# A change to a kernel

A Trainium2 kernel in raw Bass. Each change is traced through the code before it is run; then its result is given, and at the end why.

## The inputs

From the reference program:

~~~python
kernel_name = 'mk_lm_tower_d2_tok_ids512_r4_a0b03f'
~~~

The reference program's inputs, by name, type and shape:

~~~text
x: int32 [4, 512]
itok_BS_0_4999: int32 [4, 512]
fside_BS_numeric_value: float32 [4, 512]
mask_BS_i1_0: int32 [4, 512]
L0_tok_event_table: float32 [5000, 128]
L0_tok_value_table: float32 [1250, 128]
L0_tok_w1: float32 [1, 64]
L0_tok_b1: float32 [64]
L0_tok_w2: float32 [64, 128]
L0_tok_b2: float32 [128]
L0_attn_Wq: float32 [128, 128]
L0_attn_bq: float32 [128]
L0_attn_Wk: float32 [128, 128]
L0_attn_bk: float32 [128]
L0_attn_Wv: float32 [128, 128]
L0_attn_bv: float32 [128]
L0_attn_Wo: float32 [128, 128]
L0_attn_bo: float32 [128]
L0_ffn_Wq: float32 [128, 1024]
L0_ffn_bq: float32 [1024]
L0_ffn_keys: float32 [8, 2, 64, 64]
L0_ffn_w_down: float32 [4096, 128]
L0_ffn_w_up: float32 [4096, 128]
L1_attn_w_q: float32 [128, 512]
L1_attn_w_k: float32 [128, 512]
L1_attn_w_v: float32 [128, 512]
L1_attn_w_out: float32 [512, 128]
L1_attn_b_out: float32 [128]
L1_ffn_gate_weight: float32 [128, 16]
L1_ffn_w1: float32 [16, 128, 128]
L1_ffn_b1: float32 [16, 128]
L1_ffn_w2: float32 [16, 128, 128]
L1_ffn_b2: float32 [16, 128]
~~~

## The kernel

This version passes the check below. Parts that the changes do not touch are left out, as marked.

~~~python
import concourse.bass as bass
from concourse import mybir
from contextlib import ExitStack
# ... lines 4 to 11 stand in the diff
    B, S, D = 4, 512, 128
    TPB = S // P
    NT = B * TPB
    EPS = 1e-5
    HD = tok_w1.shape[0]
    H = 8
# ... lines 18 to 22 left out
    NK, TOP = 64, 8
    HK = H * TOP
    NU, NV = 128, 32
# ... lines 26 to 31 stand in the diff
    EMB = (0, 4, 5, 6)
    VD, VP = GP - 1, GP + 1
    LOGITS = (0, 1, 6)
    GATED = 9
    with ExitStack() as ctx:
        def sb(name, shape, dt=F32):
            return ctx.enter_context(nc.sbuf_tensor(name, shape, dt))
        def sem(name):
            return ctx.enter_context(nc.semaphore(name))
        bank = [ctx.enter_context(nc.psum_tensor(f"bank{i}", [P, 512], F32))[:, :] for i in range(2)]
# ... lines 42 to 47 stand in the diff
        mhalf = sb("mhalf", [P, TPB * H])
        phalf = sb("phalf", [P, TPB * H])
        def h_tile(t):
            return h[:, ds(t * D, D)]
        stats = sb("stats", [P, TPB, 6])
        mv = sb("mv", [P, TPB, 2])
        veps = sb("veps", [P, TPB])
        rstd = sb("rstd", [P, TPB])
        xn = sb("xn", [P, TPB, D])
        xnT = sb("xnT", [P, S])
# ... lines 58 to 67 left out
        wd_t = sb("wd", [P, NV * P])
        wu_t = sb("wu", [P, NV * D])
        wd = wd_t[:].rearrange("p (v u) -> p v u", v=NV)
# ... lines 71 to 74 left out
            def sb(self, name, shape, dt=F32):
                return self.stack.enter_context(nc.sbuf_tensor(name, shape, dt))
# ... lines 77 to 92 left out
        idx_v = sb("idx_v", [P, NT], I32)
        mask_i = sb("mask_i", [P, NT], I32)
        mask_f = sb("mask_f", [P, NT])
# ... lines 96 to 107 left out
        q4 = qkv0[:, :, 0:D].rearrange("p j (h d) -> p j h d", h=H)
        k4 = qkv0[:, :, D:2 * D].rearrange("p j (h d) -> p j h d", h=H)
        qa = q_aug[:].rearrange("p (j h) a -> p j h a", j=TPB)
# ... lines 111 to 157 stand in the diff
        wo1 = sD.sb("wo1", [P, H, D])
        wq1 = wd_t[:, 0:1024]
# ... lines 160 to 171 left out
        rmax = sE.sb("rmax", [P, 2, NT])
# ... lines 173 to 180 left out
        consts, v_zero = sem("consts_ready"), sem("v0_cleared")
# ... lines 182 to 186 left out
        class LN:
            def __init__(self, n):
                self.var = sem(n + "_var_ready")
                self.rstd = sem(n + "_rstd_ready")
                self.xn = sem(n + "_xn_ready")
                self.ps = sem(n + "_xnT_in_psum")
                self.sb = sem(n + "_xnT_in_sbuf")
        lnB, lnC, lnD, lnE = LN("lnB"), LN("lnC"), LN("lnD"), LN("lnE")
        class ATT:
            def __init__(self, n, mem, oT, group, scale):
                self.mem, self.oT, self.group, self.scale = mem, oT, group, scale
# ... lines 198 to 209 left out
                self.add = sem(n + "_h_added")
        a0, a1 = ATT("a0", mB, oT0, HPG, 1.0), ATT("a1", mD, oT1, 1, DH1 ** -0.5)
        qkv_ps, qkv_sb = sem("qkv_in_psum"), sem("qkv_in_sbuf")
        squares, dev_rdy, k_aug_rdy = sem("squares"), sem("q_centred"), sem("k_aug_ready")
        sig2, sigma, nf, enf, aug = sem("q_var"), sem("q_sigma"), sem("q_nf"), sem("q_exp_nf"), sem("aug_ready")
# ... lines 215 to 228 stand in the diff
        hid_ps, hid_sb, y_ps, y_add, b2_ps = sem("hid_in_psum"), sem("hid_ready"), sem("y_in_psum"), sem("y_added"), sem("b2_in_psum")
        seq_done = sem("sequence_done")
# ... lines 231 to 233 left out
        def _(sp):
# ... lines 235 to 253 left out
            sp.wait_ge(a0.add, B)
            sp.dma_start(vals_t[:, 0:1024], pk_wqT).then_inc(ld_pk, 16)
            sp.dma_start(vals_t[:, 1024:2048], pk_keys).then_inc(ld_pk, 16)
            sp.wait_ge(relu_rdy, NT * NV // IG)
# ... lines 258 to 260 left out
            sp.wait_ge(ffn_add, NT)
# ... lines 262 to 270 left out
        def _(pool):
# ... lines 272 to 276 left out
            nc.gpsimd.affine_select(out=ident[:], in_=ident[:], compare_op=ALU.not_equal, fill=1.0, base=0,
                                    pattern=[[-1, P]], channel_multiplier=1).then_inc(consts, 1)
            def gather(b):
                for t in range(b * TPB, (b + 1) * TPB):
                    for rows, idx, table in ((ev_rows, idx_e, event_table), (vv_rows, idx_v, value_table)):
                        nc.gpsimd.indirect_dma_start(
                            out=rows[:, t * D:(t + 1) * D], out_offset=None, in_=table,
                            in_offset=bass.IndirectOffsetOnAxis(ap=idx[:, t:t + 1].bitcast(U32), axis=0)).then_inc(gath[b], 16)
# ... lines 285 to 287 left out
            def rstd_step(ln, i, n):
                pool.wait_ge(ln.var, i + 1)
                nc.gpsimd.tensor_tensor(rstd[:, 0:n], veps[:, 0:n], mhalf[:, 0:n], ALU.pow).then_inc(ln.rstd, 1)
            def normalise(a, b):
                m = a.mem
                for s in range(UNITS):
# ... lines 294 to 296 left out
                    nc.gpsimd.tensor_tensor(m.en[:, s % 3, :], m.e[:, s % 3, :],
                                            m.rrec[:, s % 4:s % 4 + 1].to_broadcast([P, S]),
                                            ALU.mult).then_inc(a.nr, 1)
            def powers0(b):
                rstd_step(lnB, b, TPB)
                if isinstance(b, int) and b == 0:
# ... lines 303 to 308 left out
            with pool.Fori(0, B - 1) as b:
                normalise(a0, b)
# ... lines 311 to 359 stand in the diff
                rstd_step(lnD, b + 1, TPB)
            normalise(a1, B - 1)
            with pool.Fori(0, B) as b:
                rstd_step(lnE, b, TPB)
        @block.scalar
        def _(act):
            def copy_xnT(ln, i, n=S, src=None, dst=None):
                act.wait_ge(ln.ps, i + 1)
                nc.scalar.copy(xnT[:, 0:n] if dst is None else dst,
                               bank[7][:, 0:n]).then_inc(ln.sb, 1)
            def attention(a, b, next_ln=None):
# ... lines 371 to 385 left out
                def outT(g):
                    act.wait_ge(a.pv, b * UNITS + TPB * a.group * (g + 1))
                    nc.scalar.copy(a.oT[:, g, :], bank[4 + g % 2]).then_inc(a.ots, 1)
# ... lines 389 to 399 left out
            for b in range(B):
                nc.scalar.activation(tanhT[0:HD, b * S:(b + 1) * S], num_b[:, b * S:(b + 1) * S], ACT.Tanh,
                                     bias=b1c[:, 0:1], scale=w1c[:, 0:1]).then_inc(tanh_done, 1)
            def heads0(b):
# ... lines 404 to 411 left out
                nc.scalar.copy(k_st[:, :, :, 0, :].bitcast(F32R), k_aug[:].unsqueeze(2).to_broadcast([P, TPB * H, 2, AUG])).then_inc(st_hi, 1)
# ... lines 413 to 417 left out
                for n in range(H):
                    act.wait_ge(augT_ps, b * 2 * H + n + 1)
                    nc.scalar.copy(mB.kT[:, 0, n, :], bank[n % 4][:, :]).then_inc(augT_act, 1)
                    if n == 3:
                        act.wait_ge(nf, b + 1)
                        nc.scalar.activation(st0[:, 6], st0[:, 5], ACT.Exp, scale=-1.0).then_inc(enf, 1)
                act.wait_ge(aug, b + 1)
                nc.scalar.copy(q_st[:, :, 0:2, :].bitcast(F32R), q_aug[:].unsqueeze(2).to_broadcast([P, TPB * H, 2, AUG])).then_inc(st_hi, 1)
                for n in range(0, H, 2):
                    act.wait_ge(augT_ps, b * 2 * H + H + n + 1)
                    nc.scalar.copy(mB.qT[:, n, :], bank[n % 4][:, :]).then_inc(augT_act, 1)
            copy_xnT(lnB, 0)
            heads0(0)
            with act.Fori(0, B - 1) as b:
                attention(a0, b, lnB)
                heads0(b + 1)
            attention(a0, B - 1)
# ... lines 435 to 486 stand in the diff
                    if c >= 2:
                        act.wait_ge(vals_pool, t * VP + c)
# ... lines 489 to 519 stand in the diff
                    src = bank[n % 4][:, :]
                    if n < H:
                        nc.scalar.mul(mD.qT[:, n, :], src, a1.scale).then_inc(p1_hi, 1)
                    elif n < 2 * H:
                        nc.scalar.copy(mD.kT[:, 0, n - H, :], src).then_inc(p1_hi, 1)
                    else:
                        nc.scalar.copy(mD.v[:, n - 2 * H, :, 0:DH1],
                                       src.rearrange("p (h d) -> p h d", h=H)).then_inc(p1_hi, 1)
            copy_xnT(lnD, 0)
            heads1(0)
            with act.Fori(0, B - 1) as b:
# ... lines 531 to 533 left out
            for b in range(B):
                act.wait_ge(lnE.ps, b + 1)
                nc.scalar.copy(xnT[:], bank[7][:, :])
                nc.scalar.copy(xnT_all[:, b * S:(b + 1) * S], bank[7][:, :]).then_inc(lnE.sb, 1)
# ... lines 538 to 547 left out
            def keep_y0(e):
                act.wait_ge(y_ps, e + 1)
                nc.scalar.copy(y0[:, e, :], bank[2 + e % 2]).then_inc(y0_sb, 1)
            gelu(0, 0)
            act.wait_ge(affT_ps, 1)
            nc.scalar.copy(affT, bank[7][:, :]).then_inc(affT_sb, 1)
            for e in range(1, NE):
                gelu(0, e)
                keep_y0(e - 1)
                if e == GATED + 1:
                    act.wait_ge(gN_ps, 1)
                    nc.scalar.copy(gN, bank[6][:, :]).then_inc(gN_rdy, 1)
# ... lines 560 to 564 left out
        def _(dve):
            V = nc.vector
            def ln_stats(ln, first, n):
                for j in range(n):
                    V.bn_stats(stats[:, j, :], h_tile(first + j))
                dve.drain()
                for j in range(n):
                    V.bn_aggr(mv[:, j, :], stats[:, j, :])
                dve.drain()
                V.tensor_scalar(veps[:, 0:n], mv[:, 0:n, 1], EPS, None, ALU.add).then_inc(ln.var, 1)
            def ln_scale(ln, i, first, n):
                if ln is lnE and i:
                    dve.wait_ge(ln.ps, i)
                dve.wait_ge(ln.rstd, i + 1)
                for j in range(n):
                    last = V.tensor_scalar(xn[:, j, :], h_tile(first + j), mv[:, j, 0:1], rstd[:, j:j + 1],
                                           ALU.subtract, ALU.mult)
                last.then_inc(ln.xn, 1)
            def layer_norm(ln, i, first, n):
                ln_stats(ln, first, n)
                ln_scale(ln, i, first, n)
            def attention(a, b, next_ln=None):
# ... lines 587 to 596 left out
                def expT_lo(s):
                    hd, j = s // TPB, s % TPB
                    dve.wait_ge(a.hi, b * UNITS + s + 1)
                    part = m.eT[:, hd % 2, :, :, j * P:(j + 1) * P]
# ... lines 601 to 625 left out
            def embed(b):
                span = slice(b * S, (b + 1) * S)
# ... lines 628 to 636 left out
            def heads0(b, before=None):
# ... lines 638 to 680 left out
                V.tensor_tensor(st0[:, 5], st0[:, 3], st0[:, 4], ALU.mult).then_inc(nf, 1)
# ... lines 682 to 690 left out
                V.tensor_tensor(qa[:, :, :, 0:DH0], q4, wide(10), ALU.mult)
# ... lines 692 to 694 left out
                V.tensor_tensor(q_st[:, :, 2:4, :].bitcast(F32R), q_aug[:].unsqueeze(2).to_broadcast([P, TPB * H, 2, AUG]),
                                q_st[:, :, 0:2, :], ALU.subtract).then_inc(st_lo, 1)
# ... lines 697 to 700 left out
            layer_norm(lnB, 0, 0, TPB)
            heads0(0)
            with dve.Fori(0, B - 1) as b:
                attention(a0, b, lnB)
                heads0(b + 1, b)
            attention(a0, B - 1)
            residual(a0, B - 1)
# ... lines 708 to 723 stand in the diff
                dve.drain()
                V.tensor_tensor(pe_[:], b8[:], b8[:, :, 0:1].to_broadcast([P, H, TOP]),
                                ALU.subtract).then_inc(best, 1)
# ... lines 727 to 841 stand in the diff
                for n in range(2 * H + TPB):
                    if n == 2 * H and before is not None:
                        residual(a1, before)
                    dve.wait_ge(p1_hi, b * (2 * H + TPB) + n + 1)
                    src = bank[n % 4][:, :]
                    if n < H:
                        half = mD.qT[DH1:P, n, :]
                        V.scalar_tensor_tensor(half, src[DH1:P, :], a1.scale, half.bitcast(F32),
                                               ALU.mult, ALU.subtract).then_inc(p1_lo, 1)
                    elif n < 2 * H:
                        V.tensor_tensor(mD.kT[:, 1, n - H, :], src, mD.kT[:, 0, n - H, :].bitcast(F32),
                                        ALU.subtract).then_inc(p1_lo, 1)
                    else:
                        part = mD.v[:, n - 2 * H, :, :]
                        V.tensor_tensor(part[:, :, DH1:P], src.rearrange("p (h d) -> p h d", h=H),
                                        part[:, :, 0:DH1].bitcast(F32), ALU.subtract).then_inc(p1_lo, 1)
            layer_norm(lnD, 0, 0, TPB)
# ... lines 859 to 874 left out
            V.tensor_tensor(l3, l3, rmax[:, 0].unsqueeze(2).to_broadcast([P, NT, NE]),
                            ALU.subtract).then_inc(lg_exp_in, 1)
# ... lines 877 to 881 left out
            V.tensor_tensor(aff.rearrange("p j b e -> p (j b) e")[:, :, 0:NE], l3,
                            rmax[:, 1].unsqueeze(2).to_broadcast([P, NT, NE]), ALU.mult).then_inc(aff_rdy, 1)
            dve.wait_ge(affT_sb, 1)
            for r in range(CAP // 8):
                src = work if r else affT
# ... lines 887 to 928 left out
        def _(pe):
            mm, tp = nc.tensor.matmul, nc.tensor.transpose
            def transpose_xn(ln, i, n=TPB):
                pe.wait_ge(ln.xn, i + 1)
                for j in range(n):
                    last = tp(bank[7][:, j * P:(j + 1) * P], xn[:, j, :], ident[:])
                last.then_inc(ln.ps, 1)
# ... lines 936 to 967 left out
            def project(a, b, wo, bo):
                pe.wait_ge(a.ots, b * a.groups + a.groups)
                for j in range(TPB):
                    dst = bank[6][:, j * D:(j + 1) * D]
# ... lines 972 to 990 left out
            def heads0(b, before=None):
                pe.wait_ge(lnB.sb, b + 1)
                for j in range(TPB):
                    mm(bank[j][:, 0:3 * D], xnT[:, j * P:(j + 1) * P], wqkv0[:], start=True, stop=True).then_inc(qkv_ps, 1)
# ... lines 995 to 997 left out
                for n in range(2 * H):
# ... lines 999 to 1005 left out
                    for j in range(TPB):
                        row = j * H + n % H
                        src = q_st[:, row, :, :].rearrange("p q a -> p (q a)") if n >= H else \
# ... lines 1009 to 1016 left out
            with pe.Fori(0, B - 1) as b:
# ... lines 1018 to 1021 left out
            pe.wait_ge(bq_b, 1)
            pe.wait_ge(ld_pk, 48)
            for k, lhs in enumerate((wqT_s, bqb_s)):
                for q in range(2):
                    for n in range(H // 2):
                        hd = q * (H // 2) + n
                        last = mm(bank[2 * k + q][:, n * P:(n + 1) * P], lhs[:, hd, :], keys_s[:, hd, :],
                                  start=True, stop=True)
# ... lines 1030 to 1109 stand in the diff
                for part in range(2):
                    last = mm(bank[LOGITS[s % 3]][:, :], mD.qT[:, hd, j * P:(j + 1) * P], mD.kT[:, part, hd, :],
                              start=(part == 0), stop=(part == 1))
# ... lines 1113 to 1116 left out
            def heads1(b, before=None):
                pe.wait_ge(lnD.sb, b + 1)
                for n in range(2 * H + TPB):
                    if n == 2 * H and before is not None:
# ... lines 1121 to 1123 left out
                    if n < 2 * H:
                        w = (wq1, wk1)[n // H][:, (n % H) * P:(n % H + 1) * P]
                        last = mm(bank[n % 4][:, :], w, xnT[:], start=True, stop=True)
# ... lines 1127 to 1192 left out
def kernel(**inputs):
# ... lines 1194 to 1197 left out
    P, H, NK = 128, 8, 64
# ... lines 1199 to 1246 left out
~~~

## The check

Each version is built for the chip and then run in the instruction-level simulator with its race detector on. The run must end, and the outputs must be finite and agree with the reference within bounds. A version can fail by a data race, a semaphore race, a deadlock, NaN or inf, wrong values, a read of memory that it has not written, or a refusal by the build. The simulator fills memory that was never written with NaN and refuses most reads of bytes that still belong to an earlier tile.

## Change 1, to the kernel above

~~~diff
--- before.py
+++ after.py
@@ -4,8 +4,8 @@
 def tower(nc, x_idx, val_idx, num_rows, mask_idx, event_table, value_table, tok_w1, tok_b1, tok_w2b2,
           a0_wqkv, a0_bqkv, a0_wo, a0_bo, pk_wqT, pk_bq, pk_keys, pk_down, pk_up,
           a1_wq, a1_wk, a1_wv, a1_wo, a1_bo, moe_gate, moe_w1, moe_b1, moe_w2, moe_b2, out):
-    F32, BF16, F32R = mybir.dt.float32, mybir.dt.bfloat16, mybir.dt.float32r
-    I32, U32 = mybir.dt.int32, mybir.dt.uint32
+    F32, F16, F32R = mybir.dt.float32, mybir.dt.float16, mybir.dt.float32r
+    I32, U32, U16 = mybir.dt.int32, mybir.dt.uint32, mybir.dt.uint16
     ALU, ACT, AX = mybir.AluOpType, mybir.ActivationFunctionType, mybir.AxisListType
     ds = bass.ds
     P = 128
@@ -26,6 +26,9 @@
     HALF = P // 2
     GT = 16
     GP = HALF // GT
+    T2 = HALF // 2
+    P_UNIT = 1024.0
+    NG = NV // 4
     IG = 4
     NE, CAP = 16, S // 16 * 2
     EP = 32
@@ -42,6 +45,7 @@
         quad = ctx.enter_context(nc.psum_tensor("quad", [P, 4, 512], F32))
         bank += [quad[:, i, :] for i in range(4)]
         bank += [ctx.enter_context(nc.psum_tensor(f"bank{i}", [P, 512], F32))[:, :] for i in (6, 7)]
+        uvpT16 = bank[7].bitcast(F16)[:, 256:256 + 4 * P].rearrange("p (n t) -> p n t", n=4)
         h = sb("h", [P, NT * D])
         ident = sb("ident", [P, P])
         ones = sb("ones", [P, P])
@@ -111,47 +115,47 @@
         ka = k_aug[:].rearrange("p (j h) a -> p j h a", j=TPB)
         sB.close()
         sC = Scope()
-        relu_in = sC.sb("relu_in", [P, NV, P])
+        relu_in_t = sC.sb("relu_in", [P, 2, NV, P])
         vals_t = sC.sb("vals", [P, NV * P])
         vals = vals_t[:].rearrange("p (v t) -> p v t", v=NV)
-        one_u_t = sC.sb("one_u", [P, NU, HALF], BF16)
-        iota_u_t = sC.sb("iota_u", [P, NU, HALF], BF16)
-        one_u, iota_u = one_u_t[:], iota_u_t[:]
-        one_v = sC.sb("one_v", [P, NV, HALF], BF16)
-        w_v = sC.sb("w_v", [P, 3, 2, NV, HALF], BF16)
-        iota8 = sC.sb("iota8", [P, 1, TOP])
+        one_u = sC.sb("one_u", [P, T2, NU, 2], F16)
+        one_v = sC.sb("one_v", [P, T2, NV, 2], F16)
+        w_v = sC.sb("w_v", [P, T2, 2, 2, NV, 2], F16)
+        iota_u = sC.sb("iota_u", [P, NU, 2], F16)
+        iota8 = sC.sb("iota8", [P, TOP, HK], F16)
+        ident16 = sC.sb("ident16", [P, P], F16)
         wqT_s = vals_t[:, 0:1024].rearrange("p (h d) -> p h d", h=H)
         keys_s = vals_t[:, 1024:2048].rearrange("p (h n) -> p h n", h=H)
         bqb_s = vals_t[:, 2048:3072].rearrange("p (h t) -> p h t", h=H)
         keyw = sC.sb("keyw", [P, H * P])
-        keyb = sC.sb("keyb", [1, 2, H * P], F32R)
-        ones_r = sC.sb("ones_r", [1, P], F32R)
-        sc = sC.sb("sc", [P, H, 2, NK])
+        keyb = sC.sb("keyb", [P, H * P], F32R)
+        ones_r = sC.sb("ones_r", [P, P], F32R)
+        sc = sC.sb("sc", [P, 2, H, 2, NK])
         m8 = sC.sb("m8", [P, H, 2, TOP])
         i8 = sC.sb("i8", [P, H, 2, TOP], U32)
-        i8f = sC.sb("i8f", [P, H, TOP])
+        i8e = sC.sb("i8e", [P, 2, TOP, H, TOP], F16)
         g_sb = sC.sb("g_sb", [P, 3, GT * NV])
         pair_s = sC.sb("pair_s", [P, H, TOP, TOP])
         b8 = sC.sb("b8", [P, H, TOP])
-        bi = sC.sb("bi", [P, H, TOP], U32)
-        bab = sC.sb("bab", [P, 2, HK], U32)
-        ext = sC.sb("ext", [P, 2, HK, TOP])
-        ij = sC.sb("ij", [P, 2, HK])
-        jhi = sC.sb("jhi", [P, HK])
-        uvp = sC.sb("uvp", [P, 3, 2, HK])
+        bi = sC.sb("bi", [P, H, TOP], U16)
+        bab = sC.sb("bab", [P, 2, HK], U16)
+        ext = sC.sb("ext", [P, 2, TOP, HK], F16)
+        ij = sC.sb("ij", [P, 2, HK], F16)
+        jhi = sC.sb("jhi", [P, HK], F16)
+        uvp = sC.sb("uvp", [P, 4, 2, HK], F16)
+        p32 = sC.sb("p32", [P, HK])
         pe_ = sC.sb("pe_", [P, H, TOP])
         pz = sC.sb("pz", [P, 2, H])
-        uT = sC.sb("uT", [P, HALF], BF16)
-        vT = sC.sb("vT", [P, HALF], BF16)
-        pT = sC.sb("pT", [P, HALF])
-        pres = sC.sb("pres", [P, 2, HALF])
-        psp = sC.sb("psp", [P, 3, HALF], BF16)
+        uv = sC.sb("uv", [P, 2, 2, HALF], F16)
+        psp = sC.sb("psp", [P, 2, T2, 2, 2, 2], F16)
         sC.close()
-        def weigh_args(c, k, bank_copy):
+        def weigh_args(t, c, k, weights):
             tok = slice(c * GT + k * GT // 2, c * GT + (k + 1) * GT // 2)
             return (vals.rearrange("p v (q t) -> p v q t", q=2)[:, :, :, tok],
-                    relu_in[:].rearrange("p v (q t) -> p v q t", q=2)[:, :, :, tok],
-                    bank_copy.rearrange("p (t q v) -> p v q t", q=2, v=NV), ALU.mult)
+                    relu_in_t[:, t % 2].rearrange("p v (q t) -> p v q t", q=2)[:, :, :, tok],
+                    weights.rearrange("p (t q v) -> p v q t", q=2, v=NV), ALU.mult)
+        def xnT_tile(t):
+            return xnT[:, (t % TPB) * P:(t % TPB + 1) * P]
         sD = Scope()
         mD = AttentionMemory("a1", sD, 2)
         oT1 = sD.sb("oT1", [P, H, S])
@@ -215,14 +219,13 @@
         st_hi, st_lo, v0_hi, v0_lo = sem("stack_hi"), sem("stack_lo"), sem("v0_hi"), sem("v0_lo")
         augT_ps, augT_act, augT_dve = sem("augT_in_psum"), sem("augT_by_act"), sem("augT_by_dve")
         p1_ps, p1_hi, p1_lo = sem("proj1_in_psum"), sem("proj1_hi"), sem("proj1_lo")
-        bq_b, kw_ps, kw_sb = sem("bq_spread"), sem("keyw_in_psum"), sem("keyw_in_sbuf")
-        sc_ps, sc_sb, best, pexp, uvp_rdy = sem("scores_in_psum"), sem("scores_in_sbuf"), sem("best_ready"), sem("pexp"), sem("uvp_ready")
+        bq_b, kw_ps, kw_sb, kb_lo = sem("bq_spread"), sem("keyw_in_psum"), sem("keyw_in_sbuf"), sem("keyb_lo")
+        kb_zero = sem("keyb_cleared")
+        sc_ps, sc_sb, idx_rdy, i8e_rdy = sem("scores_in_psum"), sem("scores_in_sbuf"), sem("first_indices"), sem("indices_expanded")
+        best, pexp, uvp_rdy = sem("best_ready"), sem("pexp"), sem("uvp_ready")
         uvpT_ps, uvpT_sb, onehot = sem("uvpT_in_psum"), sem("uvpT_in_sbuf"), sem("onehot_ready")
-        g_cp, vals_pool = sem("g_copied"), sem("vals_by_pool")
-        kb_lo, xnT_in = sem("keyb_lo"), sem("xnT_for_inner")
-        i8f_rdy = sem("second_index_as_float")
-        place_rdy, ext_rdy, psp_rdy, w_second = sem("second_place_one_hot"), sem("second_index_picked"), sem("weight_parts_ready"), sem("second_half_weights")
-        g_ps, vals_rdy, in_ps, relu_rdy = sem("g_in_psum"), sem("vals_ready"), sem("inner_in_psum"), sem("relu_ready")
+        g_ps, g_cp, vals_rdy, vals_pool = sem("g_in_psum"), sem("g_copied"), sem("vals_ready"), sem("vals_by_pool")
+        in_ps, relu_rdy = sem("inner_in_psum"), sem("relu_ready")
         ffn_ps, ffn_add = sem("ffn_in_psum"), sem("ffn_added")
         lg_ps, lg_exp_in, lg_exp, aff_rdy = sem("gate_in_psum"), sem("gate_exp_in"), sem("gate_exp"), sem("aff_ready")
         affT_ps, affT_sb, gT_rdy, gN_ps, gN_rdy = sem("affT_in_psum"), sem("affT_in_sbuf"), sem("gT_ready"), sem("gN_in_psum"), sem("gN_ready")
@@ -311,49 +314,24 @@
                 powers0(b + 1)
             normalise(a0, B - 1)
             pool.wait_ge(a0.add, B)
-            nc.gpsimd.iota(iota_u, [[1, NU], [0, HALF]], base=0, channel_multiplier=0,
-                           allow_small_or_imprecise_dtypes=True).then_inc(consts, 1)
-            nc.gpsimd.iota(iota8[:], [[0, 1], [1, TOP]], base=0, channel_multiplier=0,
-                           allow_small_or_imprecise_dtypes=True).then_inc(consts, 1)
-            nc.gpsimd.memset(w_v[:], 0.0)
+            nc.gpsimd.iota(iota_u[:], [[1, NU], [0, 2]], base=0, channel_multiplier=0,
+                           allow_small_or_imprecise_dtypes=True)
+            nc.gpsimd.iota(iota8[:], [[1, TOP], [0, HK]], base=0, channel_multiplier=0,
+                           allow_small_or_imprecise_dtypes=True)
+            nc.gpsimd.tensor_copy(ident16[:], ident[:])
+            nc.gpsimd.memset(psp[:], 0.0)
             nc.gpsimd.memset(ones_r[:].bitcast(F32), 1.0).then_inc(consts, 1)
-            def pick_second(t):
-                pool.wait_ge(i8f_rdy, t + 1)
-                pool.wait_ge(place_rdy, t + 1)
-                nc.gpsimd.tensor_tensor(ext[:, 1].rearrange("p (h k) a -> p h k a", h=H),
-                                        ext[:, 1].rearrange("p (h k) a -> p h k a", h=H),
-                                        i8f[:].unsqueeze(2).to_broadcast([P, H, TOP, TOP]),
-                                        ALU.mult).then_inc(ext_rdy, 1)
-            def weights_second(t):
-                pool.drain()
-                pool.wait_ge(psp_rdy, t + 1)
-                for n in range(2):
-                    tok = slice(n * HALF // 2, (n + 1) * HALF // 2)
-                    for k in range(1, 3):
-                        last = nc.gpsimd.tensor_tensor(w_v[HALF:P, k, 1, :, tok], one_v[HALF:P, :, tok],
-                                                       psp[HALF:P, k, tok].unsqueeze(1).to_broadcast([HALF, NV, HALF // 2]),
-                                                       ALU.mult)
-                    last.then_inc(w_second, 1)
-                pool.drain()
             def weigh_second(t):
                 for n, (c, k, slot) in enumerate(((0, 0, 2), (0, 1, 0), (1, 1, 1), (2, 1, 0), (3, 1, 1))):
                     pool.wait_ge(g_cp, t * VP + n + 1)
-                    nc.gpsimd.tensor_tensor(*weigh_args(c, k, g_sb[:, slot, :])).then_inc(vals_pool, 1)
-            rstd_step(lnC, 0, 1)
-            rstd_step(lnC, 1, 1)
-            rstd_step(lnC, 2, 1)
-            pick_second(0)
-            weights_second(0)
-            with pool.Fori(0, NT - 3) as t:
+                    if n == 0:
+                        pool.wait_ge(relu_rdy, (t + 1) * NG)
+                    nc.gpsimd.tensor_tensor(*weigh_args(t, c, k, g_sb[:, slot, :])).then_inc(vals_pool, 1)
+            rstd_step(lnC, 0, TPB)
+            for t in range(NT):
                 weigh_second(t)
-                pick_second(t + 1)
-                rstd_step(lnC, t + 3, 1)
-                weights_second(t + 1)
-            for t in range(NT - 3, NT - 1):
-                weigh_second(t)
-                pick_second(t + 1)
-                weights_second(t + 1)
-            weigh_second(NT - 1)
+                if t % TPB == 0 and t // TPB + 1 < B:
+                    rstd_step(lnC, t // TPB + 1, TPB)
             rstd_step(lnD, 0, TPB)
             with pool.Fori(0, B - 1) as b:
                 normalise(a1, b)
@@ -435,52 +413,52 @@
             for n in range(2):
                 act.wait_ge(kw_ps, n + 1)
                 nc.scalar.copy(keyw[:, n * 512:(n + 1) * 512], bank[n][:, :]).then_inc(kw_sb, 1)
+            act.wait_ge(kb_zero, 1)
             for n in range(2):
                 act.wait_ge(kw_ps, n + 3)
-                nc.scalar.copy(keyb[:, 0, n * 512:(n + 1) * 512], bank[2 + n][0:1, :]).then_inc(kw_sb, 1)
-            def relu_inner(t):
-                if not (isinstance(t, int) and t == 0):
-                    act.wait_ge(vals_rdy, t * VD)
-                    act.wait_ge(vals_pool, t * VP)
-                for g in range(NV // IG):
-                    act.wait_ge(in_ps, t * (NV // IG) + g + 1)
-                    nc.scalar.activation(relu_in[:, IG * g:IG * g + IG, :],
+                nc.scalar.copy(keyb[0:1, n * 512:(n + 1) * 512], bank[2 + n][0:1, :]).then_inc(kw_sb, 1)
+            def copy_xnT_tile(t):
+                copy_xnT(lnC, t, P, dst=xnT_tile(t))
+            def copy_scores(t):
+                if t >= 2:
+                    act.wait_ge(idx_rdy, t - 1)
+                for q in range(2):
+                    act.wait_ge(sc_ps, t * 2 + q + 1)
+                    nc.scalar.copy(sc[:, t % 2, 4 * q:4 * q + 4].rearrange("p h a n -> p (h a n)"),
+                                   bank[q][:, :]).then_inc(sc_sb, 1)
+            def relu_inner(t, first, last):
+                if first == 0 and t >= 2:
+                    act.wait_ge(vals_rdy, (t - 1) * VD)
+                    act.wait_ge(vals_pool, (t - 1) * VP)
+                for g in range(first, last):
+                    act.wait_ge(in_ps, t * NG + g + 1)
+                    nc.scalar.activation(relu_in_t[:, t % 2, IG * g:IG * g + IG, :],
                                          bank[g % 2][:, :].rearrange("p (v t) -> p v t", v=IG),
-                                         ACT.Relu).then_inc(relu_rdy, 1)
+                                         ACT.Relu, scale=1.0 / P_UNIT).then_inc(relu_rdy, 1)
+            def expand_indices(t):
+                act.wait_ge(idx_rdy, t + 1)
+                if t:
+                    act.wait_ge(uvp_rdy, t)
+                for s in range(2):
+                    last = nc.scalar.copy(i8e[:, s], i8[:, :, s, :].rearrange("p h a -> p a h")
+                                          .unsqueeze(3).to_broadcast([P, TOP, H, TOP]))
+                last.then_inc(i8e_rdy, 1)
             def softmax_exp(t):
                 act.wait_ge(best, t + 1)
                 nc.scalar.activation(pe_[:], pe_[:], ACT.Exp).then_inc(pexp, 1)
-            def xnT_for_inner(t):
-                if not (isinstance(t, int) and t == 0):
-                    act.wait_ge(in_ps, t * (NV // IG))
-                nc.scalar.copy(xnT[:, 0:P], xnT[:, P:2 * P]).then_inc(xnT_in, 1)
-            def copy_xnT_tile(t):
-                copy_xnT(lnC, t, P, dst=xnT[:, P:2 * P])
             def copy_uvpT(t):
                 act.wait_ge(uvpT_ps, t + 1)
-                for dst, c in ((uT, 1), (vT, 2), (pT, 3)):
-                    for q in range(2):
-                        last = nc.scalar.copy(dst[q * HALF:(q + 1) * HALF, :],
-                                              bank[7][q * HALF:(q + 1) * HALF,
-                                                      c * P + q * HALF:c * P + (q + 1) * HALF])
+                if t >= 2:
+                    act.wait_ge(onehot, (t - 1) * GP)
                 for q in range(2):
                     rows = slice(q * HALF, (q + 1) * HALF)
-                    last = nc.scalar.copy(psp[rows, 0], bank[7][rows, 3 * P + q * HALF:3 * P + (q + 1) * HALF])
+                    src = uvpT16[rows, :, q * HALF:(q + 1) * HALF]
+                    nc.scalar.copy(uv[rows, t % 2], src[:, 0:2])
+                    last = nc.scalar.copy(psp[rows, t % 2, :, :, q, :].rearrange("p t k a -> p k t a"),
+                                          src[:, 2:4].rearrange("p k (t a) -> p k t a", a=2))
                 last.then_inc(uvpT_sb, 1)
-            def copy_scores(t):
-                if not (isinstance(t, int) and t == 0):
-                    act.wait_ge(best, t)
-                for q in range(2):
-                    act.wait_ge(sc_ps, t * 2 + q + 1)
-                    nc.scalar.copy(sc[:, 4 * q:4 * q + 4].rearrange("p h a n -> p (h a n)"),
-                                   bank[q][:, :]).then_inc(sc_sb, 1)
-            def second_index(t):
-                act.wait_ge(best, t + 1)
-                if not (isinstance(t, int) and t == 0):
-                    act.wait_ge(ext_rdy, t)
-                nc.scalar.copy(i8f[:], i8[:, :, 1, :]).then_inc(i8f_rdy, 1)
-            def copy_weights(t):
-                for c in range(GP):
+            def copy_weights(t, first, last):
+                for c in range(first, last):
                     act.wait_ge(g_ps, t * GP + c + 1)
                     if c == 0:
                         nc.scalar.copy(g_sb[:, 2, :], quad[:, 0, :]).then_inc(g_cp, 1)
@@ -489,31 +467,35 @@
                     nc.scalar.copy(g_sb[:, c % 2, :], quad[:, 2 * (c % 2) + 1, :]).then_inc(g_cp, 1)
             copy_xnT_tile(0)
             copy_scores(0)
-            act.drain()
-            xnT_for_inner(0)
-            relu_inner(0)
             copy_xnT_tile(1)
+            copy_scores(1)
+            relu_inner(0, 0, NG)
+            expand_indices(0)
             softmax_exp(0)
-            second_index(0)
-            copy_scores(1)
+            copy_xnT_tile(2)
+            copy_scores(2)
             copy_uvpT(0)
-            act.drain()
-            xnT_for_inner(1)
-            with act.Fori(0, NT - 2) as t:
-                copy_weights(t)
-                copy_xnT_tile(t + 2)
-                softmax_exp(t + 1)
-                second_index(t + 1)
-                copy_scores(t + 2)
-                copy_uvpT(t + 1)
-                relu_inner(t + 1)
-                xnT_for_inner(t + 2)
-            copy_weights(NT - 2)
-            softmax_exp(NT - 1)
-            second_index(NT - 1)
-            copy_uvpT(NT - 1)
-            relu_inner(NT - 1)
-            copy_weights(NT - 1)
+            expand_indices(1)
+            softmax_exp(1)
+            copy_uvpT(1)
+            for t in range(NT):
+                copy_weights(t, 0, 2)
+                if t + 3 < NT:
+                    copy_xnT_tile(t + 3)
+                    copy_scores(t + 3)
+                copy_weights(t, 2, GP)
+                if t + 1 < NT:
+                    relu_inner(t + 1, 0, 2)
+                if t + 2 < NT:
+                    expand_indices(t + 2)
+                if t + 1 < NT:
+                    relu_inner(t + 1, 2, 4)
+                if t + 2 < NT:
+                    softmax_exp(t + 2)
+                if t + 1 < NT:
+                    relu_inner(t + 1, 4, NG)
+                if t + 2 < NT:
+                    copy_uvpT(t + 2)
             def heads1(b):
                 for n in range(2 * H + TPB):
                     act.wait_ge(p1_ps, b * (2 * H + TPB) + n + 1)
@@ -708,16 +690,22 @@
             dve.drain()
             dve.wait_ge(ld_pk, 48)
             V.tensor_copy(bqb_s, bq_s[:].unsqueeze(2).to_broadcast([P, H, P])).then_inc(bq_b, 1)
-            def half_max():
+            def half_max(t):
+                dve.wait_ge(sc_sb, 2 * t + 2)
                 for n in range(2 * H):
-                    V.max(m8[:, n // 2, n % 2, :], sc[:, n // 2, n % 2, :])
-                dve.drain()
-            def half_index(q):
+                    V.max(m8[:, n // 2, n % 2, :], sc[:, t % 2, n // 2, n % 2, :])
+                dve.drain()
+            def half_index(t, q):
+                if q == 0 and t:
+                    dve.wait_ge(i8e_rdy, t)
                 for n in range(q * H, q * H + H):
-                    V.max_index(i8[:, n // 2, n % 2, :], m8[:, n // 2, n % 2, :], sc[:, n // 2, n % 2, :])
+                    last = V.max_index(i8[:, n // 2, n % 2, :], m8[:, n // 2, n % 2, :], sc[:, t % 2, n // 2, n % 2, :])
+                if q:
+                    last.then_inc(idx_rdy, 1)
             def pair_scores():
                 V.tensor_tensor(pair_s[:], m8[:, :, 0, :].unsqueeze(3).to_broadcast([P, H, TOP, TOP]),
                                 m8[:, :, 1, :].unsqueeze(2).to_broadcast([P, H, TOP, TOP]), ALU.add)
+                dve.drain()
             def pair_best():
                 for n in range(H):
                     V.max(b8[:, n, :], pair_s[:, n].rearrange("p a b -> p (a b)"))
@@ -727,115 +715,101 @@
                 for n in range(H):
                     V.max_index(bi[:, n, :], b8[:, n, :], pair_s[:, n].rearrange("p a b -> p (a b)"))
                 dve.drain()
-            def expert_numbers(t, ln_tile=None):
-                if ln_tile is not None:
-                    V.bn_stats(stats[:, 0, :], h_tile(ln_tile))
+            def expert_numbers(t):
+                both = [P, 2, HK]
                 flat = bi[:].rearrange("p h k -> p (h k)")
                 V.tensor_scalar(bab[:, 1], flat, TOP - 1, None, ALU.bitwise_and)
                 V.tensor_scalar(bab[:, 0], flat, 3, None, ALU.logical_shift_right)
                 dve.wait_ge(pexp, t + 1)
                 V.tensor_reduce(pz[:, 0], pe_[:], AX.X, ALU.add)
                 dve.drain()
-                for s in (1, 0):
-                    last = V.tensor_tensor(ext[:, s], bab[:, s].unsqueeze(2).to_broadcast([P, HK, TOP]),
-                                           iota8[:].to_broadcast([P, HK, TOP]), ALU.is_equal)
-                    if s:
-                        last.then_inc(place_rdy, 1)
+                V.tensor_tensor(ext[:], bab[:].unsqueeze(2).to_broadcast([P, 2, TOP, HK]),
+                                iota8[:].unsqueeze(1).to_broadcast([P, 2, TOP, HK]), ALU.is_equal)
                 V.reciprocal(pz[:, 1], pz[:, 0])
-                if ln_tile is not None:
-                    V.bn_aggr(mv[:, 0, :], stats[:, 0, :])
-                dve.drain()
-                if ln_tile is not None:
-                    V.tensor_scalar(veps[:, 0:1], mv[:, 0:1, 1], EPS, None, ALU.add).then_inc(lnC.var, 1)
-                V.tensor_tensor(ext[:, 0].rearrange("p (h k) a -> p h k a", h=H),
-                                ext[:, 0].rearrange("p (h k) a -> p h k a", h=H),
-                                i8[:, :, 0, :].unsqueeze(2).to_broadcast([P, H, TOP, TOP]), ALU.mult)
-                V.tensor_tensor(uvp[:, 2].rearrange("p q (h k) -> p q h k", h=H),
-                                pe_[:].unsqueeze(1).to_broadcast([P, 2, H, TOP]),
-                                pz[:, 1].unsqueeze(1).unsqueeze(3).to_broadcast([P, 2, H, TOP]), ALU.mult)
-                dve.drain()
-                V.tensor_reduce(ij[:, 0], ext[:, 0], AX.X, ALU.add)
-                dve.wait_ge(ext_rdy, t + 1)
-                V.tensor_reduce(ij[:, 1], ext[:, 1], AX.X, ALU.add)
+                dve.drain()
+                dve.wait_ge(i8e_rdy, t + 1)
+                V.tensor_tensor(ext[:], ext[:], i8e[:].rearrange("p s a h k -> p s a (h k)"), ALU.mult)
+                V.scalar_tensor_tensor(p32[:].rearrange("p (h k) -> p h k", h=H), pe_[:], P_UNIT,
+                                       pz[:, 1].unsqueeze(2).to_broadcast([P, H, TOP]), ALU.mult, ALU.mult)
+                dve.drain()
+                V.tensor_tensor(ext[:, :, 0:4], ext[:, :, 0:4], ext[:, :, 4:8], ALU.add)
+                if t:
+                    dve.wait_ge(uvpT_ps, t)
+                V.tensor_copy(uvp[:, 2], p32[:].unsqueeze(1).to_broadcast(both))
+                dve.drain()
+                V.tensor_tensor(ext[:, :, 0:2], ext[:, :, 0:2], ext[:, :, 2:4], ALU.add)
+                V.tensor_tensor(uvp[:, 3], p32[:].unsqueeze(1).to_broadcast(both), uvp[:, 2], ALU.subtract)
+                dve.drain()
+                V.tensor_tensor(ij[:], ext[:, :, 0], ext[:, :, 1], ALU.add)
                 dve.drain()
                 V.tensor_scalar(jhi[:], ij[:, 1], float(NV), None, ALU.is_ge)
                 dve.drain()
-                both = [P, 2, HK]
                 V.scalar_tensor_tensor(uvp[:, 0], ij[:, 0:1].to_broadcast(both), 2.0,
                                        jhi[:].unsqueeze(1).to_broadcast(both), ALU.mult, ALU.add)
-                if not (isinstance(t, int) and t == NT - 1):
-                    dve.wait_ge(sc_sb, 2 * (t + 2))
                 V.scalar_tensor_tensor(uvp[:, 1], jhi[:].unsqueeze(1).to_broadcast(both), -float(NV),
                                        ij[:, 1:2].to_broadcast(both), ALU.mult, ALU.add).then_inc(uvp_rdy, 1)
-            def one_hots(t, meanwhile=None):
-                if not (isinstance(t, int) and t == NT - 1):
-                    half_max()
+            def token_pairs(row, n, values):
+                return row.rearrange("p (t a) -> p t a", a=2).unsqueeze(2).to_broadcast([P, n, values, 2])
+            def one_hots(t):
                 dve.wait_ge(uvpT_sb, t + 1)
-                V.tensor_tensor(pres[:, 0], pT[:], psp[:, 0], ALU.subtract)
-                dve.drain()
-                V.tensor_copy(psp[:, 1], pres[:, 0])
-                dve.drain()
-                V.tensor_tensor(psp[:, 2], pres[:, 0], psp[:, 1], ALU.subtract)
-                V.tensor_tensor(one_v[:], iota_u[:, 0:NV, :], vT[:].unsqueeze(1).to_broadcast([P, NV, HALF]),
-                                ALU.is_equal).then_inc(psp_rdy, 1)
-                if meanwhile is not None:
-                    meanwhile()
-                dve.drain()
-                for k in range(3):
-                    for q in range(2 if k == 0 else 1):
-                        rows = slice(q * HALF, (q + 1) * HALF)
-                        V.tensor_tensor(w_v[rows, k, q], one_v[rows],
-                                        psp[rows, k].unsqueeze(1).to_broadcast([HALF, NV, HALF]), ALU.mult)
+                V.tensor_tensor(one_v[:], iota_u[:, 0:NV].unsqueeze(1).to_broadcast([P, T2, NV, 2]),
+                                token_pairs(uv[:, t % 2, 1], T2, NV), ALU.is_equal)
+                dve.drain()
+                V.tensor_tensor(w_v[:].rearrange("p t k q v a -> p t (k q) v a"),
+                                one_v[:].unsqueeze(2).to_broadcast([P, T2, 4, NV, 2]),
+                                psp[:, t % 2].rearrange("p t k q a -> p t (k q) a").unsqueeze(3).to_broadcast([P, T2, 4, NV, 2]),
+                                ALU.mult)
+                n = GT // 2
                 for c in range(GP):
-                    tok = slice(c * GT, (c + 1) * GT)
-                    V.tensor_tensor(one_u[:, :, tok], iota_u[:, :, tok],
-                                    uT[:, tok].unsqueeze(1).to_broadcast([P, NU, GT]),
+                    V.tensor_tensor(one_u[:, c * n:(c + 1) * n], iota_u[:].unsqueeze(1).to_broadcast([P, n, NU, 2]),
+                                    token_pairs(uv[:, t % 2, 0, c * GT:(c + 1) * GT], n, NU),
                                     ALU.is_equal).then_inc(onehot, 1)
             def weigh(t, c):
                 dve.wait_ge(g_ps, t * GP + c + 1)
                 if c == 1:
-                    dve.wait_ge(relu_rdy, (t + 1) * (NV // IG))
-                V.tensor_tensor(*weigh_args(c, 0, quad[:, 2 * (c % 2), :])).then_inc(vals_rdy, 1)
+                    dve.wait_ge(relu_rdy, (t + 1) * NG)
+                V.tensor_tensor(*weigh_args(t, c, 0, quad[:, 2 * (c % 2), :])).then_inc(vals_rdy, 1)
             def ffn_residual(t):
                 dve.wait_ge(ffn_ps, t + 1)
                 V.tensor_tensor(h_tile(t), h_tile(t), bank[6][:, 0:D], ALU.add).then_inc(ffn_add, 1)
+            V.memset(keyb[:].bitcast(F32), 0.0).then_inc(kb_zero, 1)
             for n in range(2):
                 dve.wait_ge(kw_sb, n + 3)
-                part = keyb[:, :, n * 512:(n + 1) * 512]
-                V.tensor_tensor(part[:, 1], bank[2 + n][0:1, :], part[:, 0].bitcast(F32), ALU.subtract).then_inc(kb_lo, 1)
-            dve.wait_ge(consts, 4)
-            layer_norm(lnC, 0, 0, 1)
-            dve.wait_ge(sc_sb, 2)
-            ln_stats(lnC, 1, 1)
-            ln_scale(lnC, 1, 1, 1)
-            half_max()
-            half_index(0)
-            half_index(1)
-            pair_scores()
-            dve.drain()
-            pair_best()
-            expert_numbers(0, 2)
-            one_hots(0, lambda: ln_scale(lnC, 2, 2, 1))
-            def spread_and_best(t, ln_tile=None):
+                cols = slice(n * 512, (n + 1) * 512)
+                V.tensor_tensor(keyb[32:33, cols], bank[2 + n][0:1, :], keyb[0:1, cols].bitcast(F32),
+                                ALU.subtract).then_inc(kb_lo, 1)
+            layer_norm(lnC, 0, 0, TPB)
+            dve.wait_ge(consts, 2)
+            for t in range(2):
+                half_max(t)
+                half_index(t, 0)
+                half_index(t, 1)
+                pair_scores()
+                pair_best()
+                expert_numbers(t)
+            for t in range(NT):
+                one_hots(t)
+                if t:
+                    ffn_residual(t - 1)
+                ahead = t + 2 < NT
+                if t % TPB == 0 and t // TPB + 1 < B:
+                    ln_stats(lnC, t + TPB, TPB)
+                if ahead:
+                    half_max(t + 2)
                 weigh(t, 1)
-                half_index(0)
+                if ahead:
+                    half_index(t + 2, 0)
                 weigh(t, 2)
-                half_index(1)
-                pair_scores()
+                if ahead:
+                    half_index(t + 2, 1)
+                    pair_scores()
                 weigh(t, 3)
-                dve.drain()
-                pair_best()
-                expert_numbers(t + 1, ln_tile)
-            with dve.Fori(0, NT - 3) as t:
-                spread_and_best(t, t + 3)
-                one_hots(t + 1, lambda: ln_scale(lnC, t + 3, t + 3, 1))
-                ffn_residual(t)
-            for t in range(NT - 3, NT - 1):
-                spread_and_best(t)
-                one_hots(t + 1)
-                ffn_residual(t)
-            for c in range(1, GP):
-                weigh(NT - 1, c)
+                if ahead:
+                    pair_best()
+                    expert_numbers(t + 2)
+                if t % TPB == 0 and t // TPB + 1 < B:
+                    dve.wait_ge(lnC.ps, t + TPB)
+                    ln_scale(lnC, t // TPB + 1, t + TPB, TPB)
             ffn_residual(NT - 1)
             dve.drain()
             def heads1(b, before=None):
@@ -1030,80 +1004,82 @@
                     last.then_inc(kw_ps, 1)
             pe.wait_ge(kw_sb, 4)
             pe.wait_ge(kb_lo, 2)
-            pe.wait_ge(consts, 4)
+            pe.wait_ge(consts, 2)
             pe.wait_ge(ld_exp, 32)
-            def scores(t):
+            def scores(t, inner_done):
+                pe.wait_ge(lnC.xn, t // TPB + 1)
+                if t:
+                    pe.wait_ge(lnC.sb, t)
+                tp(bank[7][:, 0:P], xn[:, t % TPB, :], ident[:]).then_inc(lnC.ps, 1)
                 pe.wait_ge(lnC.sb, t + 1)
-                if not (isinstance(t, int) and t == 0):
-                    pe.wait_ge(relu_rdy, NV // IG if isinstance(t, int) and t == 1 else (t - 1) * (NV // IG))
+                if inner_done:
+                    pe.wait_ge(relu_rdy, inner_done * NG)
+                elif t:
+                    pe.wait_ge(sc_sb, 2 * t)
                 for q in range(2):
                     span = slice(q * 512, (q + 1) * 512)
-                    mm(bank[q][:, :], xnT[:, P:2 * P], keyw[:, span], start=True, stop=False)
-                    mm(bank[q][:, :], ones_r[:], keyb[:, 0, span], start=False, stop=False)
-                    mm(bank[q][:, :], ones_r[:], keyb[:, 1, span], start=False, stop=True).then_inc(sc_ps, 1)
+                    mm(bank[q][:, :], xnT_tile(t), keyw[:, span], start=True, stop=False)
+                    mm(bank[q][:, :], ones_r[:], keyb[:, span], start=False, stop=True).then_inc(sc_ps, 1)
             def transpose_uvp(t):
                 pe.wait_ge(uvp_rdy, t + 1)
-                for n in range(3):
-                    last = tp(bank[7][:, (n + 1) * P:(n + 2) * P], uvp[:, n].rearrange("p q k -> p (q k)"), ident[:])
+                if t:
+                    pe.wait_ge(uvpT_sb, t)
+                for n in range(4):
+                    last = tp(uvpT16[:, n], uvp[:, n].rearrange("p q k -> p (q k)"), ident16[:])
                 last.then_inc(uvpT_ps, 1)
             def inner(t, newest):
-                pe.wait_ge(xnT_in, t + 1)
-                for g in range(NV // IG):
-                    if newest is None:
-                        pe.wait_ge(relu_rdy, t * (NV // IG) + g - 1)
-                    elif g < 2:
+                for g in range(NG):
+                    if newest is not None and g < 2:
                         pe.wait_ge(sc_sb, newest * 2 + g + 1)
                     else:
-                        pe.wait_ge(relu_rdy, t * (NV // IG) + g - 1)
+                        pe.wait_ge(relu_rdy, t * NG + g - 1)
                     for q in range(IG):
-                        last = mm(bank[g % 2][:, q * P:(q + 1) * P], wd[:, IG * g + q, :], xnT[:, 0:P],
+                        last = mm(bank[g % 2][:, q * P:(q + 1) * P], wd[:, IG * g + q, :], xnT_tile(t),
                                   start=True, stop=True)
                     last.then_inc(in_ps, 1)
-            def spread(t):
-                for c in range(GP):
+            def spread(t, first, last):
+                for c in range(first, last):
                     pe.wait_ge(onehot, t * GP + c + 1)
-                    if c % 2 == 0:
-                        pe.wait_ge(w_second, 2 * t + c // 2 + 1)
+                    if c < 2 and t:
+                        pe.wait_ge(g_cp, t * VP)
+                        pe.wait_ge(vals_rdy, t * VD)
                     if c >= 2:
                         pe.wait_ge(g_cp, t * VP + c)
-                    if c >= 3:
-                        pe.wait_ge(vals_rdy, t * VD + c - 2)
+                    if c == 3:
+                        pe.wait_ge(vals_rdy, t * VD + 1)
                     for i in range(GT):
                         half_pair = GT // 2
-                        out_cols = slice(i % half_pair * 2 * NV, (i % half_pair + 1) * 2 * NV)
-                        for k in range(3):
-                            last = mm(quad[:, 2 * (c % 2) + i // half_pair, out_cols], one_u[:, :, c * GT + i],
-                                      w_v[:, k, :, :, c * GT + i].rearrange("p q v -> p (q v)"),
-                                      start=(k == 0), stop=(k == 2))
-                    last.then_inc(g_ps, 1)
-            def combine(t, between=None):
+                        cols = slice(i % half_pair * 2 * NV, (i % half_pair + 1) * 2 * NV)
+                        pair = c * GT + i
+                        for k in range(2):
+                            made = mm(quad[:, 2 * (c % 2) + i // half_pair, cols], one_u[:, pair // 2, :, pair % 2],
+                                      w_v[:, pair // 2, k, :, :, pair % 2].rearrange("p q v -> p (q v)"),
+                                      start=(k == 0), stop=(k == 1))
+                    made.then_inc(g_ps, 1)
+            def combine(t):
                 pe.wait_ge(vals_rdy, (t + 1) * VD)
                 pe.wait_ge(vals_pool, (t + 1) * VP)
+                if t:
+                    pe.wait_ge(ffn_add, t)
                 for v in range(NV):
-                    if v == 3 * NV // 4 and between is not None:
-                        between()
                     last = mm(bank[6][:, 0:D], vals[:, v, :], wu[:, v, :], start=(v == 0), stop=(v == NV - 1))
                 last.then_inc(ffn_ps, 1)
-            def next_scores(t):
-                if not (isinstance(t, int) and t == 1):
-                    pe.wait_ge(uvpT_sb, t - 1)
-                transpose_xn(lnC, t, 1)
-                scores(t)
-            transpose_xn(lnC, 0, 1)
-            scores(0)
-            inner(0, 0)
-            next_scores(1)
+            scores(0, 0)
+            scores(1, 0)
+            inner(0, 1)
             transpose_uvp(0)
-            with pe.Fori(0, NT - 2) as t:
-                spread(t)
-                next_scores(t + 2)
-                combine(t, lambda: transpose_uvp(t + 1))
-                inner(t + 1, t + 2)
-            spread(NT - 2)
-            combine(NT - 2, lambda: transpose_uvp(NT - 1))
-            inner(NT - 1, None)
-            spread(NT - 1)
-            combine(NT - 1)
+            scores(2, 1)
+            transpose_uvp(1)
+            for t in range(NT):
+                spread(t, 0, 2)
+                if t + 3 < NT:
+                    scores(t + 3, t + 1)
+                spread(t, 2, GP)
+                if t + 1 < NT:
+                    inner(t + 1, t + 3 if t + 3 < NT else None)
+                combine(t)
+                if t + 2 < NT:
+                    transpose_uvp(t + 2)
             pe.wait_ge(ld_a1, 64)
             def logits1(s):
                 hd, j = s // TPB, s % TPB
~~~

### Trace

1. The hunks in order.
- Types: `F16` replaces `BF16`, and `U16` is added. Constants `T2`=32, `P_UNIT`=1024, `NG`=8.
- `uvpT16`: fp16 view of `bank[7]`, elements 256..767.
- Scope `sC`: `relu_in_t`, `sc`, `uv` and `psp` get two slots; `i8e`, `ident16`, `p32` are new; `keyb` and `ones_r` span 128 partitions; `xnT_tile` uses slot `t % 4`.
- Semaphores: `kb_zero`, `idx_rdy`, `i8e_rdy` added; `xnT_in`, `ext_rdy`, `psp_rdy`, `w_second`, `place_rdy`, `i8f_rdy` removed.
- Pool: constants with one `consts` increment, `weigh_second`, `rstd_step` per batch.
- ACT: new copy helpers and an unrolled schedule.
- DVE: fp16 index picking, `one_hots`, layer norm per batch.
- PE: `scores` holds the `xn` transpose; `next_scores` is removed with its wait on `uvpT_sb`; `spread` and `combine` get new waits.

2. Constants. HALF=64, GT=16, GP=4, VD=3, VP=5, NT=16. `consts` went 1 (`affine_select`) + 3 = 4, matching the old waits; now 1 + 1 = 2, matching `wait_ge(consts, 2)`. Only the last Pool instruction increments. The Trainium skill (GPSIMD Engine Reference) gives order per core, and each core handles its own partitions, so the last completion follows each core's earlier writes.

3. Space, per partition. `relu_in` +16 KiB, `iota_u` about −15.5, `w_v` 24→16, `sc` +4, `keyb` 8→4, `ext` 4→2, `i8e` +2, `iota8` +1. The scope shrinks by several KiB.

4. Operands. The fp16 transposes write unit-step runs of 128 elements starting at byte 512, so pairs are aligned words. `keyb[32:33]` is written from one PSUM and one SBUF input, both at partition 0. The `w_v` product has four free dims as written; they collapse to three (`one_v`: 64×32, 0×4, 1×64; `psp`: 2×128, 0×32, 1×2). Whether the builder merges them, and whether `max_index` takes `U16`, the Trainium skill does not say. No printed operand is shown to be illegal.

5. First writes. `keyb`: DVE memset, `kb_zero`, ACT row 0, `kw_sb`, DVE row 32, `kb_lo`; PE waits `kw_sb` 4 and `kb_lo` 2, and ones × zero rows add nothing. `psp`: the Pool memset zeroes the off-half blocks; ACT's first write follows `uvpT_ps`, which follows PE's `consts` wait. `uv`: both halves written in `copy_uvpT`. Every new buffer has a writer before its reader.

6. Double-buffered SBUF.
- `sc` slot: `copy_scores(2)` waits `idx_rdy` ≥ 1, the end of `half_index(0,1)`.
- `i8`: `half_index(t,0)` waits `i8e_rdy` ≥ t. `i8e`: `expand_indices(t)` waits `uvp_rdy` ≥ t.
- `uv`/`psp`: `copy_uvpT(2)` waits `onehot` ≥ 4, the end of `one_hots(0)`.
- `relu_in_t`: `relu_inner(2)` waits `vals_rdy` 3 and `vals_pool` 5.
- `one_u`/`w_v`: `one_hots(t+1)` comes after `weigh(t,3)`, which waited `g_ps` ≥ 4t+4.
- `uvp`: `dve.wait_ge(uvpT_ps, t)` precedes its first write.
- `xn`: at t=0 `ln_scale` waits `lnC.ps` ≥ 4, at t=4 ≥ 8, at t=8 ≥ 12, each the last transpose of the batch.
These close on the quoted waits.

7. Banks 0 and 1. `scores(1,0)` waits `sc_sb` 2; `inner(0,1)` waits `sc_sb` 3 and 4; `scores(2,1)` waits `relu_rdy` 8. Could `scores(3,1)` overwrite the scores of tile 2? It waits `lnC.sb` ≥ 4, an ACT copy placed after `copy_scores(2)` on ScalarE's FIFO queue. `inner(14,None)` at g=0 waits `relu_rdy` 111, the g=6 read of bank 0 for tile 13. Nothing is left open here.

8. `quad` and bank 6. c=0,1 wait `g_cp` 5t and `vals_rdy` 3t; c=2 waits `g_cp` 5t+2; c=3 waits `g_cp` 5t+3 and `vals_rdy` 3t+1. `combine` waits `ffn_add` ≥ t. Each earlier reader is covered.

9. Bank 7 in the prologue. The `xn` transpose writes bytes 0..511, `uvpT16` holds bytes 512..1535; both cover all 128 partitions of one bank. PE order: `scores(0)`, `scores(1)`, `inner`, `transpose_uvp(0)`, `scores(2)`, `transpose_uvp(1)`. `copy_uvpT(0)` stands after `copy_scores(2)`, which waits `sc_ps`, so the transpose of tile 2 is over. `transpose_uvp(1)` waits `uvpT_sb` ≥ 1, and PE has already passed `lnC.sb` ≥ 3. The prologue is ordered up to this point.

10. Bank 7 at t=0. ACT runs `copy_uvpT(1)`, reading `uvpT16` and raising `uvpT_sb` to 2. PE goes on to `spread(0,0,2)` and then `tp(bank[7][:, 0:P], xn[:, t % TPB, :], ident[:])` in `scores(3,1)`. Is this write ordered after that read? PE's waits in between:
- `onehot` ≥ 1, 2: `one_hots(0)` waited `uvpT_sb` ≥ 1 only. Earlier DVE waits on ACT are `pexp` ≥ 2, `i8e_rdy` ≥ 2, `sc_sb` ≥ 4, all raised before `copy_uvpT(1)`.
- `lnC.xn` ≥ 1: from the prologue.
- `lnC.sb` ≥ 3: `copy_xnT_tile(2)`, earlier in ACT's stream.
No wait carries `uvpT_sb` = 2. The removed `next_scores` had `pe.wait_ge(uvpT_sb, t - 1)` in front of the same transpose. In the other direction, `copy_uvpT(1)` waits only `uvpT_ps` ≥ 2, which precedes the transpose. The Trainium skill (PSUM — Partial Sum Buffer) states that two engines on one bank and quadrant collide even at disjoint columns, so a TensorE write and a ScalarE read of bank 7 are left unordered.

11. Later trips. At t=5, `scores(8,6)` meets `copy_uvpT(6)`, the last ACT step of trip 4. PE waits `g_cp` 25 (mid trip 4), `vals_rdy` 15, `onehot` 21 and 22 (carrying `uvpT_sb` 6, while 7 is needed), `lnC.sb` 8. The gap is the same. At t=12, `scores(15,13)` against `copy_uvpT(13)` repeats it; trips 13 to 15 issue no `scores`.

12. Progress. `scores(4)` in PE trip 1 needs `lnC.xn` 2, given at the end of DVE trip 0, which needs `lnC.ps` 4 (PE trip 0) and Pool's `rstd_step(lnC,1)` after `weigh_second(0)`. `expand_indices(t+2)` needs `weigh(t,2)`, hence `spread(t,2,4)`, hence `g_cp` 5t+2, already raised by `copy_weights(t,0,2)`. No cycle appears in these chains.

13. Values. Indices up to 127 are exact in fp16; the tree sums have one non-zero term. Weights are p×1024 in two fp16 parts, about 22 bits, and the Relu scale 1/1024 cancels the factor. The bias keeps its high and low rows. Accuracy should hold.

14. Weighing. The missing order on bank 7 exists on every schedule, first between `scores(3,1)` and `copy_uvpT(1)`, and no fault was found ahead of it. A refusal of the four-dim product or of the `U16` output would come earlier but rests on unknown builder behaviour. The bytes are disjoint, so a detector tracking bytes only could let the run pass. The forecast is a PSUM bank conflict reported as a data race.

Verdict before the run: it fails with a data race (chance of passing: 22 in 100).

### Result

The version failed with a data race.

~~~text
PsumBankConflict: PSUM bank conflict (core 0): PE WRITE(bank7) and the earlier Activation READ(bank7) both use PSUM bank 7, partitions 0-31, and nothing orders them: the earlier instruction is Activation instruction #397 and engine PE is only synchronized with Activation instructions through #395.
Prior Instruction I-1533 : ACT TensorCopy out=[dt.float16@psp_set+256:[[512, 64], [4, 2], [8, 32], [1, 2]]] in=[dt.float16@bank7_set+512:[[1024, 64], [128, 2], [1, 64]]] 
Current Instruction I-8228 :  PE Matmult wait:S[lnC_xnT_in_sbuf]>=3 out=[dt.float32@bank7_set:[[512, 128], [1, 128]]] in=[dt.float32@ident_set:[[128, 128], [1, 128]], dt.float32@xn_set+384:[[512, 128], [1, 128]]] start_tensor_calc=True stop_tensor_calc=True is_transpose=True tile_size=(128, 128) tile_position=(0, 0)  update:S[lnC_xnT_in_psum]++1
~~~

## Trying a fix

Step 10 found this fault. The PE WRITE with `lnC_xnT_in_sbuf` >= 3 and input `xn_set+384` is the transpose in `scores(3, 1)`; the Activation READ at `bank7_set+512`, #397, feeds the slot 1 `psp` copy in `copy_uvpT(1)`. PE is synchronized only through #395. A `uvpT_sb` wait is needed.

~~~diff
--- before.py
+++ after.py
@@ -1011,4 +1011,6 @@
                 if t:
                     pe.wait_ge(lnC.sb, t)
+                if t >= 3:
+                    pe.wait_ge(uvpT_sb, t - 1)
                 tp(bank[7][:, 0:P], xn[:, t % TPB, :], ident[:]).then_inc(lnC.ps, 1)
                 pe.wait_ge(lnC.sb, t + 1)
~~~

Before `scores(t)` with t >= 3, PE has issued `transpose_uvp(0)` to `transpose_uvp(t - 2)`, so t - 1 copies cover every reader, including steps 11's later trips. At t = 2 the wait would deadlock, because `copy_uvpT(0)` follows `copy_scores(2)`; the guard skips it. For t >= 3 the awaited copy needs nothing from this `scores` call, so no cycle appears. A hidden later race or a value error remains possible, but no other open order was found. Chance of passing: 81 in 100.

The patched version passed the check.

The pass confirms that `uvpT_sb` ≥ t − 1 orders the pair at every t ≥ 3, and that the `t >= 3` guard leaves no deadlock in the simulator; the patched version was not run on a chip. It cures the fault and keeps the whole change. It gives up only the unsafe overlap of the tile t transpose with `copy_uvpT(t - 2)`.

## Why change 1 failed

The rule comes from the message and from the Trainium skill (PSUM — Partial Sum Buffer): two engines on one bank and quadrant need an order, whatever the columns. The old `next_scores` protected this transpose with `pe.wait_ge(uvpT_sb, t - 1)`, and the change dropped it. On a chip an overlap would raise `PSUM_COLLISION` and can corrupt the read, by that skill page.

The trace in hindsight. Step 10 decided it: it named the pair, the missing `uvpT_sb` = 2 and the wait lost with `next_scores`.

The result settles two doubts. The build accepted the `w_v` product and the `U16` output of `max_index`, which step 4 left open. The detector tracks bank and partitions, against step 14's doubt about disjoint bytes.

The failing run stopped before the later trips of step 11. In the patched version the wait asks for 7 at `scores(8)` and 14 at `scores(15)`, the values needed, and that version ran to the end. Its pass also supports step 12's progress and step 13's accuracy estimate. The trace named no second fault, and none showed.

To carry over. When a change folds or removes a helper in a schedule where two streams share one PSUM bank at different columns, list the waits that left with it, and check that any two accesses by different engines to one quadrant of that bank are ordered, in either direction and whatever their columns.
